# A change to a kernel

A Trainium2 kernel in raw Bass. Each change is traced through the code before it is run; then its result is given, and at the end why.

## The inputs

From the reference program:

~~~python
kernel_name = 'mk_seq_postln_d1_jaxref_r4_702da6'
_drawn_inputs = setup_inputs
def setup_inputs(seed: int=0):
    np.random.seed(seed)
    _w = jnp.asarray
    def _L0_attn_setup():
        import jax, jax.numpy as jnp
        import numpy as np
        B, T, D = (4, 512, 256)
        def ste_sign(x):
            return jax.lax.stop_gradient(jnp.sign(x) - x) + x
        key = jax.random.key(seed)
        kx, kq, kk, kv = jax.random.split(key, 4)
        return {'x': jax.random.normal(kx, (B, T, D), dtype=jnp.float32), 'bv_q': jax.random.normal(kq, (D,), dtype=jnp.float32) * 0.02, 'bv_k': jax.random.normal(kk, (D,), dtype=jnp.float32) * 0.02, 'bv_v': jax.random.normal(kv, (D,), dtype=jnp.float32) * 0.02}
    _L0_attn_in = _L0_attn_setup()
    def _L0_ffn_setup():
        import math
        import jax, jax.numpy as jnp
        import numpy as np
        CAPACITY_FACTOR = 1.25
        key = jax.random.key(seed)
        ks = jax.random.split(key, 5)
        B, S, H, F, E = (4, 1024, 256, 256, 32)
        scale_in = 1.0 / math.sqrt(H)
        scale_mid = 1.0 / math.sqrt(F)
        return {'x': jax.random.normal(ks[0], (B, S, H), dtype=jnp.float32), 'w_router': jax.random.normal(ks[1], (H, E), dtype=jnp.float32) * scale_in, 'w_gate': jax.random.normal(ks[2], (E, H, F), dtype=jnp.float32) * scale_in, 'w_up': jax.random.normal(ks[3], (E, H, F), dtype=jnp.float32) * scale_in, 'w_down': jax.random.normal(ks[4], (E, F, H), dtype=jnp.float32) * scale_mid}
    _L0_ffn_in = _L0_ffn_setup()
    _d = {'L0_attn_x': _L0_attn_in['x'], 'L0_attn_bv_q': _L0_attn_in['bv_q'], 'L0_attn_bv_k': _L0_attn_in['bv_k'], 'L0_attn_bv_v': _L0_attn_in['bv_v'], 'L0_ffn_w_router': _L0_ffn_in['w_router'], 'L0_ffn_w_gate': _L0_ffn_in['w_gate'], 'L0_ffn_w_up': _L0_ffn_in['w_up'], 'L0_ffn_w_down': _L0_ffn_in['w_down']}
    _x0 = _d['L0_attn_x']
    _d['L0_attn_x'] = jax.random.normal(jax.random.fold_in(jax.random.key(seed), 1), (4, 2048, 256), dtype=_x0.dtype)
    del _x0
    return _d
def setup_inputs(seed=0):
    import zlib
    import numpy as np
    out = dict(_drawn_inputs(seed))
    spreads = {}
    factors = {}
    for name, (base, spread) in spreads.items():
        noise = np.random.default_rng([zlib.crc32(name.encode()), seed]).standard_normal(out[name].shape)
        drawn = base * np.exp(spread * noise) if base else spread * noise
        out[name] = jnp.asarray(drawn.astype(out[name].dtype))
    for name, factor in factors.items():
        out[name] = (out[name] * factor).astype(out[name].dtype)
    return out
~~~

## The kernel

This version passes the check below. Parts that the changes do not touch are left out, as marked.

~~~python
from contextlib import ExitStack
import numpy as np
import concourse.bass as bass
from concourse import mybir
ALU = mybir.AluOpType
ACT = mybir.ActivationFunctionType
AX_X = mybir.AxisListType.X
F32 = mybir.dt.float32
F32R = mybir.dt.float32r
BF16 = mybir.dt.bfloat16
U32 = mybir.dt.uint32
P = 128
EPS = 1e-5
MASKED = -30000.0
SKIP = 65536.0
NOBODY = 1 << 20
GT = 4
GQ = GT * P
WRING = 5
SB = 4
PV = SB
SUM = {0: (4, 4), 1: (10, 13), 2: (25, 25), 3: (41, 41)}
STATS = {3: 3, 0: 7, 1: 16, 2: 26}
NORM = {3: (6, 6, 7, 7), 0: (11, 11, 12, 13), 1: (21, 22, 23, 23), 2: (29, 31, 31, 31)}
TURN = {3: 6, 0: 11, 1: 20, 2: 30}
COPY = {3: 8, 0: 16, 1: 27, 2: 33}
ROUTE = {3: 8, 0: 15, 1: 25, 2: 31}
PICK = {3: 9, 0: 19, 1: 27, 2: 34}
COUNT = {3: 9, 0: 18, 1: 27, 2: 34}
EXPS = {3: 12, 0: 20, 1: 29, 2: 38}
PLACE = {3: 12, 0: 23, 1: 31, 2: 38}
GATE = {3: (13, 16), 0: (20, 21), 1: (28, 30), 2: (38, 39)}
AHEAD = (0, 1)
SIGN = {2: 3, 3: 19, 0: 27, 1: 32}
PREP = {2: 3, 3: 16, 0: 25, 1: 34}
QUERY = {2: 6, 3: 19, 0: 30, 1: 39}
KEY = {1: (1, 4), 2: (10, 10), 3: (20, 22), 0: (37, 38)}
VHIGH = {2: 13, 3: 27, 0: 33, 1: 39}
def kernel_body(nc, x, bv_q, bv_k, bv_v, w_router, w_gate, w_up, w_down, out):
    B, T, D = x.shape
    E, _, F = w_gate.shape
    NT = B * T // P
    NG = T // GQ
    DC, FC = D // P, F // P
    N_TOK = B * T
    CAP = -(-5 * N_TOK // (4 * E))
    ROW = D + 2
    CT = -(-CAP // P)
    CFULL = CAP // P
    CREST = CAP - CFULL * P
    SLOTS = E * CAP
    ZR = 2
    assert NG == 4 and DC == 2 and FC == 2 and NT == 64 and CREST > 0 and E == 32
    STEPS = [(g, j) for g in range(NG) for j in range(GT * g + GT)]
    OFF = [0, 4, 12, 24]
    NS = len(STEPS)
    END = [OFF[g] + GT * g + GT for g in range(NG)]
    U = 4
    assert (E - 4) % U == 0
    out_rows = out.rearrange("b t d -> (b t) d")
    buf = nc.dram_tensor("expert_rows", [SLOTS, ROW], F32)
    buf_rows = buf.ap()
    with ExitStack() as ctx:
        def sb(name, shape, dt):
            return ctx.enter_context(nc.sbuf_tensor(name, shape, dt))
        def sem(name):
            return ctx.enter_context(nc.semaphore(name))
        ps = ctx.enter_context(nc.psum_tensor("ps", [P, 8, 512], F32))
# ... lines 69 to 73 left out
        iota_d = sb("iota_d", [P, GT, E], F32)
# ... lines 75 to 93 left out
        small = sb("small", [P, 8, GT], F32)
        xrow = sb("xrow", [P, 2, GT, ROW], F32)
        alone = sb("alone", [P, 2, GT, D], F32)
        x1_t = sb("x1_t", [P, DC, GQ], F32)
        top = sb("top", [P, GT], F32)
        cand = sb("cand", [P, GT, E], F32)
        topd = sb("topd", [P, GT], F32)
        hot = sb("hot", [P, 2, GT + 1, E], BF16)
        below = sb("below", [P, GT, E], F32)
        sg = sb("sg", [P, 2, GT, E], F32)
        quot = sb("quot", [P, GT, E], F32)
        pm = sb("pm", [P, GT, E], F32)
        over = sb("over", [P, GT], F32)
        rt = sb("rt", [P, 6, GT], F32)
        slot = sb("slot", [P, 2, GT], U32)
        raw = xall[:, 0:6 * U, :].rearrange("p (s k) f -> p s k f", k=6)
        w_h, w_l = (v_hl[:, n, 0:4 * 2, :].rearrange("p (s k) f -> p s k f", s=2) for n in range(2))
        r_flat = hl_ring[:, :, :, :].rearrange("p a r t -> p (a r t)")
        XN = DC * CAP
        x_h, x_l = (r_flat[:, n * 2 * XN:(n + 1) * 2 * XN].rearrange("p (s k t) -> p s k t", s=2, t=CAP)
                    for n in range(2))
        HN = FC * CAP
# ... lines 116 to 119 left out
        RO = CT * ROW
# ... lines 121 to 159 left out
        logits_done = sem("logits_done")
        route_step = sem("route_step")
        hot_ready = sem("hot_ready")
        below_ready = sem("below_ready")
        sg_ready = sem("sg_ready")
        counts_done = sem("counts_done")
        pos_read = sem("pos_read")
        seen_ready = sem("seen_ready")
        over_ready = sem("over_ready")
        gate_step = sem("gate_step")
        gate_ready = sem("gate_ready")
        slot_ready = sem("slot_ready")
        tok_step = sem("tok_step")
        alone_ready = sem("alone_ready")
# ... lines 174 to 196 left out
        def atleast(eng, s, value, settle=False):
            if isinstance(value, int) and value <= 0:
                return
            if settle and not isinstance(value, int):
                value = eng.to_reg(value)
                eng.wait_ge(consts, 10)
            eng.wait_ge(s, value)
        block = ctx.enter_context(nc.Block())
        M0, M1 = 6, 7
        RN = 8
        def x1_by_act(G, tiles):
            return G * GT + (min(tiles, GT // 2) if isinstance(G, int) and G == B * NG - 1 else tiles)
        def cols(k):
            g, j = STEPS[k]
            return g, j, max(0, j - GT * g) * P
        @block.sync
        def _(sp):
            def load_x(b, q):
                src = x[b, q * GQ:(q + 1) * GQ, :].rearrange("(i p) d -> p i d", p=P)
                sp.dma_start(xall[:, bass.ds(b * (T // P) + GT * q, GT), :], src).then_inc(x_in[q], 16)
# ... lines 217 to 228 left out
            def store_alone(G, par):
                atleast(sp, alone_ready, G + 1)
                dst = out_rows[bass.ds(G * GQ, GQ), :].rearrange("(i p) d -> p i d", p=P)
                sp.dma_start(dst, alone[:, par, :, :]).then_inc(alone_out[par], 16)
# ... lines 233 to 238 left out
            def load_raw(e, s):
                for n, w in enumerate((w_gate, w_up, w_down)):
                    sp.dma_start(raw[:, s, 2 * n:2 * n + 2, :],
                                 w[e].rearrange("(c p) f -> p c f", p=P)).then_inc(raw_in[s], 16)
            def load_xs(e, s):
                rows = buf_rows[bass.ds(e * CAP, CAP), :]
                sp.dma_start(xs[:, s, 0:CFULL, :],
                             rows[0:CFULL * P, :].rearrange("(i p) w -> p i w", p=P)).then_inc(xs_in[s], 16)
                sp.dma_start(xs[0:CREST, s, CFULL, :], rows[CFULL * P:CAP, :]).then_inc(xs_in[s], 16)
            last = (B - 1) * NG
            for s in range(U):
# ... lines 250 to 273 left out
        def _(pool):
# ... lines 275 to 299 left out
            def values_signed(b, q):
                atleast(pool, x_in[q], (b + 1) * 16, settle=True)
                atleast(pool, v_ready, b * NG + q, settle=True)
                g_.tensor_tensor(v_f32, xall[:, bass.ds(b * (T // P) + GT * q, GT), :],
                                 bv_row[:, :].unsqueeze(1).broadcast_to([P, GT, D]), ALU.mult).then_inc(vs_ready, 1)
            def values_low(b, q):
                sl = slice(GT * q, GT * q + GT)
                atleast(pool, vh_ready, b * NG + q + 1, settle=True)
                g_.tensor_tensor(v_hl[:, 1, sl, :], v_f32, v_hl[:, 0, sl, :].bitcast(F32), ALU.subtract)\
                    .then_inc(v_ready, 1)
            def rstd(G, par):
# ... lines 311 to 314 left out
                var = mv[:, :, 1]
                g_.tensor_scalar(small[:, 0, :], var, EPS, None, ALU.add).then_inc(rstd_step, 1)
                g_.tensor_tensor(small[:, 6, :], mv[:, :, 0], mone[:, :], ALU.mult).then_inc(rstd_step, 1)
                atleast(pool, rstd_step, base + 2, settle=True)
                g_.tensor_tensor(small[:, 1, :], small[:, 0, :], mhalf[:, :], ALU.pow).then_inc(rstd_step, 1)
                atleast(pool, rstd_step, base + 3, settle=True)
                g_.tensor_tensor(small[:, 7, :], small[:, 6, :], small[:, 1, :], ALU.mult).then_inc(rstd_step, 1)
                g_.tensor_tensor(small[:, 2, :], var, small[:, 1, :], ALU.mult).then_inc(rstd_step, 1)
                atleast(pool, rstd_step, base + 5, settle=True)
                g_.tensor_tensor(small[:, 3, :], small[:, 2, :], small[:, 1, :], ALU.mult).then_inc(rstd_step, 1)
                atleast(pool, rstd_step, base + 6, settle=True)
                g_.tensor_scalar(small[:, 4, :], small[:, 3, :], EPS / 4, None, ALU.add).then_inc(rstd_step, 1)
                atleast(pool, rstd_step, base + 7, settle=True)
                g_.tensor_tensor(small[:, 5, :], small[:, 4, :], mhalf[:, :], ALU.pow).then_inc(rstd_step, 1)
            def rows_alone(G, half, par):
                atleast(pool, rstd_step, G * RN + RN, settle=True)
                atleast(pool, x1_ready, x1_by_act(G, GT), settle=True)
                atleast(pool, alone_out[par], half * 16, settle=True)
                g_.tensor_tensor(alone[:, par, :, :], xrow[:, par, :, 0:D],
                                 small[:, 5, :].unsqueeze(2).broadcast_to([P, GT, D]), ALU.mult)\
                    .then_inc(alone_ready, 1)
            def token_numbers(G, par):
                g_.tensor_copy(xrow[:, par, :, D + 1].bitcast(U32), tok[:, :]).then_inc(tok_step, 1)
                atleast(pool, tok_step, G * 2 + 1, settle=True)
                g_.tensor_scalar(tok[:, :], tok[:, :], float(GQ), None, ALU.add).then_inc(tok_step, 1)
                atleast(pool, tok_step, G * 2 + 2, settle=True)
            def scatter(G, par):
                atleast(pool, gate_ready, G + 1, settle=True)
                atleast(pool, slot_ready, G + 1, settle=True)
                for i in range(GT):
                    g_.indirect_dma_start(
                        out=buf_rows, out_offset=bass.IndirectOffsetOnAxis(ap=slot[:, par, i:i + 1], axis=0),
                        in_=xrow[:, par, i, :], in_offset=None, bounds_check=SLOTS - 1,
                        oob_is_err=False).then_inc(scattered[par], 16)
# ... lines 349 to 392 left out
            def numbers(R, n):
                e, p = R * U + n, n % 2
                atleast(pool, xs_in[n % U], 32 * (R + n // U + 1), settle=True)
                if n // 2 > 1 or not isinstance(R, int) or R > 0:
                    atleast(pool, os_out[p], 16 * CT * (R * (U // 2) + n // 2 - 1), settle=True)
                for t, rows in ((slice(0, CFULL), P), (slice(CFULL, CT), CREST)):
                    g_.tensor_copy(ids[0:rows, n % U, t], xs[0:rows, n % U, t, D + 1].bitcast(U32))\
                        .then_inc(ids_half, 1)
                atleast(pool, ids_half, 2 * e + 2, settle=True)
                pool.sem_inc(ids_ready, 1)
            def second_rstd(R, n):
                e, p = R * U + n, n % 2
                atleast(pool, zmv_ready, (e + 1) * CT, settle=True)
                g_.tensor_scalar(zrs[:, p, 0, :], zmv[:, p, :, 1], EPS / 4, None, ALU.add).then_inc(zr_step, 1)
                g_.tensor_tensor(zrs[:, p, 3, :], zmv[:, p, :, 0], mone[:, 0:CT], ALU.mult).then_inc(zr_step, 1)
                atleast(pool, zr_step, 3 * e + 2, settle=True)
                g_.tensor_tensor(zrs[:, p, 1, :], zrs[:, p, 0, :], mhalf[:, 0:CT], ALU.pow)\
                    .then_inc(zr_step, 1)
                atleast(pool, zr_step, 3 * e + 3, settle=True)
                g_.tensor_tensor(zrs[:, p, 2, :], zrs[:, p, 3, :], zrs[:, p, 1, :], ALU.mult)\
                    .then_inc(zrs_ready, 1)
            def store(R, n, tiles=range(CT)):
                e, p = R * U + n, n % 2
                atleast(pool, ids_ready, e + 1, settle=True)
                for t in tiles:
                    atleast(pool, os_ready, e * CT + t + 1, settle=True)
                    rows = P if t < CFULL else CREST
                    g_.indirect_dma_start(
                        out=out_rows, out_offset=bass.IndirectOffsetOnAxis(ap=ids[0:rows, n % U, t:t + 1], axis=0),
                        in_=o_s[0:rows, p, t, :], in_offset=None, bounds_check=N_TOK - 1,
                        oob_is_err=False).then_inc(os_out[p], 16)
# ... lines 424 to 430 left out
            def turn(R, n):
                if n >= 3:
                    store(R, n - 3, range(1))
                if n >= 2:
                    second_rstd(R, n - 2)
                numbers(R, n)
                if n >= 3:
                    store(R, n - 3, range(1, CT))
# ... lines 439 to 446 left out
            RL = (E - 4) // U
# ... lines 448 to 458 left out
        def _(act):
            s_ = nc.scalar
            act.wait_ge(consts, 10)
            s_.activation(spare[:, :], spare[:, :], ACT.Sigmoid).then_inc(table_ready, 1)
            act.wait_ge(small_in, 64)
            s_.activation(bsgn[:, :, :], bvec[:, :, :], ACT.Sign).then_inc(bsgn_ready, 1)
            s_.activation(bv_row[:, :], bv_row[:, :], ACT.Sign).then_inc(bsgn_ready, 1)
            act.wait_ge(bsgn_ready, 2)
            def signs(b, q):
                act.wait_ge(x_in[q], (b + 1) * 16)
                atleast(act, sgn_turned, b * NG + q)
                s_.activation(sgn[:, :, :], xall[:, bass.ds(b * (T // P) + GT * q, GT), :], ACT.Sign)\
                    .then_inc(sgn_ready, 1)
            def values_high(b, q):
                act.wait_ge(vs_ready, b * NG + q + 1)
                atleast(act, pv_done, (b - 1) * NS + OFF[3] + GT * q + GT)
                s_.activation(v_hl[:, 0, GT * q:GT * q + GT, :], v_f32, ACT.Copy).then_inc(vh_ready, 1)
            def keys(b, q, c):
                n = b * NG + q
                act.wait_ge(qt_ready, n + 1)
                s_.activation(k_t[:, c, q * GQ:(q + 1) * GQ], q_t[:, c, q * GQ:(q + 1) * GQ], ACT.Copy,
                              scale=qk_sgn[:, c:c + 1]).then_inc(kt_ready, 1)
            def weights(b, k):
                g, j, lo = cols(k)
                n = b * NS + k
                act.wait_ge(scores_ready, n + 1)
                atleast(act, pv_done, n - WRING + 1)
                s_.activation(hl_ring[:, 0, k % WRING, lo:GQ], ps[:, k % SB, lo:GQ], ACT.Sigmoid, scale=0.25)\
                    .then_inc(ah_ready, 1)
                s_.activation(ps[:, k % SB, lo:GQ], ps[:, k % SB, lo:GQ], ACT.Sigmoid, scale=0.25)\
                    .then_inc(a_ready, 1)
            def normalise(G, turn, par, tiles=range(GT)):
                act.wait_ge(rstd_step, G * RN + 4)
                atleast(act, scattered[par], turn * 16 * GT)
                for i in tiles:
                    s_.activation(xrow[:, par, i, 0:D], res[par][:, i, :], ACT.Identity,
                                  bias=small[:, 7, i:i + 1], scale=small[:, 1, i:i + 1]).then_inc(x1_ready, 1)
            def copy_x1t(G, chunks=range(DC)):
                act.wait_ge(x1_turned, G + 1)
                atleast(act, logits_done, G)
                for c in chunks:
                    s_.activation(x1_t[:, c, :], ps[:, M0 + c, :], ACT.Copy).then_inc(x1t_ready, 1)
            def gates(G):
                act.wait_ge(below_ready, G + 1)
                atleast(act, gate_ready, G)
                s_.activation(sg[:, 0, :, :], below[:, :, :], ACT.Sigmoid).then_inc(sg_ready, 1)
                s_.activation(sg[:, 1, :, :], below[:, :, :], ACT.Sigmoid, scale=-1.0).then_inc(sg_ready, 1)
            def high_weights(R, n):
                e, s, p = R * U + n, n % U, n % 2
                act.wait_ge(raw_in[s], 48 * (R + n // U + 1))
                atleast(act, gu_done, FC * (e - 1))
                atleast(act, wl_ready, e - 1)
                s_.activation(w_h[:, p, :, :], raw[:, s, 0:4, :], ACT.Copy).then_inc(wh_ready, 1)
            def batch(b, first, last):
                for k in range(NS):
# ... lines 514 to 555 left out
            act.wait_ge(table_ready, 1)
            s_.activation(spare[:, :], spare[:, :], ACT.Silu).then_inc(table_ready, 1)
            def high_x(R, n):
                e, p = R * U + n, n % 2
                act.wait_ge(xs_turned, e + 1)
                atleast(act, gu_done, FC * (e - 1))
                atleast(act, xl_ready, e - 1)
                s_.activation(x_h[:, p, :, :], ps[:, 0:DC, 0:CAP], ACT.Copy).then_inc(xh_ready, 1)
            def silu(R, n, f):
                e = R * U + n
                act.wait_ge(gu_done, FC * e + f + 1)
                atleast(act, h_ready, FC * (e - 1) + f + 1)
                s_.activation(act_s[:, f, :], ps[:, 2 + 2 * f, 0:CAP], ACT.Silu).then_inc(silu_ready, 1)
            def second_norm(R, n):
                e, p = R * U + n, n % 2
                act.wait_ge(zrs_ready, e + 1)
                atleast(act, os_out[p], 16 * CT * (R * (U // 2) + n // 2))
                for t in range(CT):
                    rows = P if t < CFULL else CREST
                    s_.activation(o_s[0:rows, p, t, :], z[0:rows, p, t, :], ACT.Identity,
                                  bias=zrs[0:rows, p, 2, t:t + 1], scale=zrs[0:rows, p, 1, t:t + 1])\
                        .then_inc(os_ready, 1)
            def turn(R, n, ahead=True):
                if ahead and n >= 1:
                    high_weights(R, n + 1)
                silu(R, n, 0)
                if ahead:
                    high_x(R, n + 1)
                if n >= 2:
                    second_norm(R, n - 2)
                silu(R, n, 1)
# ... lines 587 to 594 left out
            RL = (E - 4) // U
# ... lines 596 to 600 left out
        def _(pe):
            mm = nc.tensor.matmul
            def keep_warm(n, bank=0, moving=q_t[:, 0, 0:GQ]):
                for _ in range(n):
                    mm(ps[:, bank, 0:moving.shape[-1]], onesb[:, :], moving, start=True, stop=True)
# ... lines 606 to 639 left out
            def turn_signs(b, q):
                n = b * NG + q
                pe.wait_ge(sgn_ready, n + 1)
                o = ps[:, M1, :].bitcast(BF16).rearrange("p (c t) -> p c t", c=DC)
                for c in range(DC):
                    for i in range(GT):
                        last = nc.tensor.transpose(o[:, c, i * P:(i + 1) * P], sgn[:, i, c * P:(c + 1) * P],
                                                   identb[:, :])
                last.then_inc(sgn_turned, 1)
            def turn_x1(G, par):
                for i in range(GT):
                    pe.wait_ge(x1_ready, G * GT + i + 1)
                    for c in range(DC):
                        last = nc.tensor.transpose(ps[:, M0 + c, i * P:(i + 1) * P],
                                                   xrow[:, par, i, c * P:(c + 1) * P], ident[:, :])
                last.then_inc(x1_turned, 1)
            def router(G):
                pe.wait_ge(x1t_ready, DC * (G + 1))
                for i in range(GT):
                    for c in range(DC):
                        last = mm(ps[:, M0, i * E:(i + 1) * E], x1_t[:, c, i * P:(i + 1) * P], w_r[:, c, :],
                                  start=(c == 0), stop=(c == DC - 1))
                last.then_inc(logits_done, 1)
            def counts(G):
                pe.wait_ge(hot_ready, G + 1)
                pe.wait_ge(seen_ready, G + 1)
                rows = hot[:, G % 2, :, :]
                for i in range(GT):
                    o = ps[:, M0, i * E:(i + 1) * E]
                    mm(o, tri[:, :], rows[:, i, :], start=True, stop=False)
                    for h in range(i):
                        mm(o, onesb[:, :], rows[:, h, :], start=False, stop=False)
                    last = mm(o, onesb[:, :], rows[:, GT, :], start=False, stop=True)
                last.then_inc(counts_done, 1)
            def batch(b, first, last):
                for k in range(NS):
# ... lines 676 to 680 left out
                    for g in (3, 0, 1, 2):
                        if g == 3 and first:
                            continue
                        G = (b - 1 if g == 3 else b) * NG + g
                        if k == TURN[g]:
                            prepared = b * NG + 2 + sum(PREP[q] < k for q in (2, 3, 0, 1))
                            if last:
                                prepared = min(prepared, B * NG)
                            atleast(pe, pos_read, G)
                            pe.wait_ge(qt_ready, prepared)
                            turn_x1(G, g % 2)
                        if k == ROUTE[g]:
# ... lines 693 to 714 left out
            G = B * NG - 1
            pe.wait_ge(al_ready, B * NS)
            keep_warm(20)
            pe.wait_ge(pos_read, G)
            for c in range(DC):
                for i in (0, 2, 1, 3):
                    if i < GT // 2:
                        pe.wait_ge(x1_ready, x1_by_act(G, i + 1))
                    else:
                        pe.wait_ge(x1_late, i + 1 - GT // 2)
                    turned = nc.tensor.transpose(ps[:, M0 + c, i * P:(i + 1) * P],
                                                 xrow[:, 1, i, c * P:(c + 1) * P], ident[:, :])
                turned.then_inc(x1_turned, 1)
# ... lines 728 to 731 left out
            def turn_x(R, n):
                e, s = R * U + n, n % U
                pe.wait_ge(xs_in[s], 32 * (R + n // U + 1))
                atleast(pe, xh_ready, e)
                atleast(pe, xl_ready, e)
                for c in range(DC):
                    for t in range(CT):
                        m = P if t < CFULL else CREST
                        last = nc.tensor.transpose(ps[:, c, t * P:t * P + m], xs[0:m, s, t, c * P:(c + 1) * P],
                                                   ident[0:m, 0:m])
                last.then_inc(xs_turned, 1)
            def gate_up(R, n, f):
                e, p = R * U + n, n % 2
                if f == 0:
                    pe.wait_ge(wl_ready, e + 1)
                    pe.wait_ge(xh_ready, e + 1)
                    pe.wait_ge(xl_ready, e + 1)
                atleast(pe, h_ready, FC * (e - 1) + f + 1)
                for u in range(2):
                    o = ps[:, 2 + 2 * f + u, 0:CAP]
                    for c in range(DC):
                        wh = w_h[:, p, 2 * u + c, f * P:(f + 1) * P]
                        wl = w_l[:, p, 2 * u + c, f * P:(f + 1) * P]
                        mm(o, wh, x_h[:, p, c, :], start=(c == 0), stop=False)
                        mm(o, wh, x_l[:, p, c, :], start=False, stop=False)
                        last = mm(o, wl, x_h[:, p, c, :], start=False, stop=(c == DC - 1))
                last.then_inc(gu_done, 1)
            def down(R, n):
                e, s, p = R * U + n, n % U, n % 2
                pe.wait_ge(h_ready, FC * (e + 1))
                pe.wait_ge(raw_in[s], 48 * (R + n // U + 1))
                atleast(pe, z_step, e * CT)
                for t in range(CT):
                    m = P if t < CFULL else CREST
                    o = ps[0:m, 6 + t // 2, (t % 2) * D:(t % 2 + 1) * D]
                    for f in range(FC):
                        last = mm(o, act_h[:, p, f, t * P:t * P + m], raw[:, s, 4 + f, :], start=(f == 0),
                                  stop=(f == FC - 1))
                    last.then_inc(y_done, 1)
            def turn(R, n, ahead=True):
                gate_up(R, n, 0)
                if ahead:
                    turn_x(R, n + 1)
                if n >= 1:
                    down(R, n - 1)
                gate_up(R, n, 1)
            pe.wait_ge(below_ready, B * NG)
            pe.wait_ge(pos_read, B * NG)
            turn_x(0, 0)
            keep_warm(8, bank=M0)
            turn(0, 0)
            turn(0, 1)
# ... lines 784 to 786 left out
            RL = (E - 4) // U
# ... lines 788 to 791 left out
        def _(dve):
            v_ = nc.vector
            dve.wait_ge(bsgn_ready, 1)
            v_.tensor_tensor(qk_sgn[:, :], bsgn[:, 0, :], bsgn[:, 1, :], ALU.mult).then_inc(qksgn_ready, 1)
            v_.memset(hot[:, 0, GT, :], 0.0).then_inc(seen_ready, 1)
            v_.memset(over[:, :], SKIP).then_inc(over_ready, 1)
            dve.wait_ge(over_ready, 1)
            dve.wait_ge(qksgn_ready, 1)
            dve.wait_ge(consts, 10)
            def queries(b, q):
                n = b * NG + q
                dve.wait_ge(sgn_turned, n + 1)
                o = ps[:, M1, :].bitcast(BF16).rearrange("p (c t) -> p c t", c=DC)
                v_.tensor_copy(q_t[:, :, q * GQ:(q + 1) * GQ], o).then_inc(qt_ready, 1)
            def low(b, k):
                g, j, lo = cols(k)
                n = b * NS + k
                r = k % WRING
                dve.wait_ge(ah_ready, n + 1)
                dve.wait_ge(a_ready, n + 1)
                atleast(dve, pv_done, n - WRING + 1)
                v_.tensor_tensor(hl_ring[:, 1, r, lo:GQ], ps[:, k % SB, lo:GQ],
                                 hl_ring[:, 0, r, lo:GQ].bitcast(F32), ALU.subtract).then_inc(al_ready, 1)
            def residual(G, i, done, par):
                dve.wait_ge(pv_done, done)
                atleast(dve, x1_ready, (G - 1) * GT)
                v_.tensor_tensor(res[par][:, i:i + 2, :], ps[:, PV + i // 2, :].rearrange("p (i d) -> p i d", d=D),
                                 xall[:, bass.ds(G * GT + i, 2), :], ALU.add).then_inc(res_ready, 2)
            def row_statistics(G, i, par):
                dve.wait_ge(res_ready, G * GT + i + 2)
                for t in (i, i + 1):
                    v_.bn_stats(stats[:, par, t, :], res[par][:, t, :]).then_inc(stats_step, 1)
            def statistics(G, par):
                row_statistics(G, GT - 2, par)
                dve.wait_ge(stats_step, (G + 1) * GT)
                atleast(dve, rstd_step, G * RN, settle=True)
                for i in range(GT):
                    v_.bn_aggr(mv[:, i, :], stats[:, par, i, :]).then_inc(mv_ready, 1)
            SN = 6
            def pick(G, part):
                base = G * SN
                if part == 0:
                    dve.wait_ge(logits_done, G + 1)
                    logits = ps[:, M0, 0:GT * E].rearrange("p (i e) -> p i e", e=E)
                    v_.tensor_reduce(top[:, :], logits, AX_X, ALU.max).then_inc(route_step, 1)
                    dve.wait_ge(route_step, base + 1)
                    atleast(dve, sg_ready, 2 * G)
                    v_.tensor_tensor(below[:, :, :], logits, top[:, :].unsqueeze(2).broadcast_to([P, GT, E]),
                                     ALU.subtract).then_inc(below_ready, 1)
                    return
                dve.wait_ge(below_ready, G + 1)
                v_.scalar_tensor_tensor(out=cand[:, :, :], in0=below[:, :, :], scalar=0.0, in1=iota_d[:, :, :],
                                        op0=ALU.is_equal, op1=ALU.mult).then_inc(route_step, 1)
                dve.wait_ge(route_step, base + 2)
                v_.tensor_reduce(topd[:, :], cand[:, :, :], AX_X, ALU.max).then_inc(route_step, 1)
                dve.wait_ge(route_step, base + 3)
                v_.tensor_tensor(hot[:, G % 2, 0:GT, :], iota_d[:, :, :],
                                 topd[:, :].unsqueeze(2).broadcast_to([P, GT, E]), ALU.is_equal)\
                    .then_inc(hot_ready, 1)
            def place(G, par):
                base = G * SN + 3
                dve.wait_ge(counts_done, G + 1)
                v_.tensor_tensor(pm[:, :, :], hot[:, G % 2, 0:GT, :],
                                 ps[:, M0, 0:GT * E].rearrange("p (i e) -> p i e", e=E), ALU.mult)\
                    .then_inc(pos_read, 1)
                with nc.allow_low_precision("whole numbers up to 64 are exact"):
                    v_.tensor_reduce(hot[:, 1 - G % 2, GT, :], hot[:, G % 2, :, :].rearrange("p i e -> p e i"), AX_X,
                                     ALU.add).then_inc(seen_ready, 1)
                dve.wait_ge(pos_read, G + 1)
                v_.tensor_reduce(rt[:, 0, :], pm[:, :, :], AX_X, ALU.add).then_inc(route_step, 1)
                dve.wait_ge(route_step, base + 1)
                v_.scalar_tensor_tensor(out=rt[:, 1, :], in0=rt[:, 0, :], scalar=CAP + 0.5, in1=over[:, :],
                                        op0=ALU.is_gt, op1=ALU.mult).then_inc(route_step, 1)
                v_.scalar_tensor_tensor(out=rt[:, 2, :], in0=topd[:, :], scalar=-float(CAP), in1=rt[:, 0, :],
                                        op0=ALU.mult, op1=ALU.add).then_inc(route_step, 1)
                dve.wait_ge(route_step, base + 3)
                v_.scalar_tensor_tensor(out=slot[:, par, :], in0=rt[:, 2, :], scalar=E * CAP - 1.0, in1=rt[:, 1, :],
                                        op0=ALU.add, op1=ALU.add).then_inc(slot_ready, 1)
            def gate(G, par, part):
                if part == 0:
                    dve.wait_ge(sg_ready, 2 * G + 2)
                    v_.reciprocal(quot[:, :, :], sg[:, 1, :, :]).then_inc(gate_step, 1)
                    dve.wait_ge(gate_step, 3 * G + 1)
                    v_.scalar_tensor_tensor(out=quot[:, :, :], in0=quot[:, :, :], scalar=2.0, in1=sg[:, 0, :, :],
                                            op0=ALU.mult, op1=ALU.mult).then_inc(gate_step, 1)
                    return
                dve.wait_ge(gate_step, 3 * G + 2)
                v_.tensor_reduce(rt[:, 3, :], quot[:, :, :], AX_X, ALU.add).then_inc(gate_step, 1)
                dve.wait_ge(gate_step, 3 * G + 3)
                v_.reciprocal(xrow[:, par, :, D], rt[:, 3, :]).then_inc(gate_ready, 1)
            def place_and_gate(G, par):
                base = G * SN + 3
                dve.wait_ge(sg_ready, 2 * G + 2)
                v_.reciprocal(quot[:, :, :], sg[:, 1, :, :]).then_inc(gate_step, 1)
                dve.wait_ge(counts_done, G + 1)
                v_.tensor_tensor(pm[:, :, :], hot[:, G % 2, 0:GT, :],
                                 ps[:, M0, 0:GT * E].rearrange("p (i e) -> p i e", e=E), ALU.mult)\
                    .then_inc(pos_read, 1)
                dve.wait_ge(gate_step, 3 * G + 1)
                v_.scalar_tensor_tensor(out=quot[:, :, :], in0=quot[:, :, :], scalar=2.0, in1=sg[:, 0, :, :],
                                        op0=ALU.mult, op1=ALU.mult).then_inc(gate_step, 1)
                dve.wait_ge(pos_read, G + 1)
                v_.tensor_reduce(rt[:, 0, :], pm[:, :, :], AX_X, ALU.add).then_inc(route_step, 1)
                dve.wait_ge(gate_step, 3 * G + 2)
                v_.tensor_reduce(rt[:, 3, :], quot[:, :, :], AX_X, ALU.add).then_inc(gate_step, 1)
                dve.wait_ge(route_step, base + 1)
                v_.scalar_tensor_tensor(out=rt[:, 1, :], in0=rt[:, 0, :], scalar=CAP + 0.5, in1=over[:, :],
                                        op0=ALU.is_gt, op1=ALU.mult).then_inc(route_step, 1)
                v_.scalar_tensor_tensor(out=rt[:, 2, :], in0=topd[:, :], scalar=-float(CAP), in1=rt[:, 0, :],
                                        op0=ALU.mult, op1=ALU.add).then_inc(route_step, 1)
                dve.wait_ge(gate_step, 3 * G + 3)
                v_.reciprocal(xrow[:, par, :, D], rt[:, 3, :]).then_inc(gate_ready, 1)
                dve.wait_ge(route_step, base + 3)
                v_.scalar_tensor_tensor(out=slot[:, par, :], in0=rt[:, 2, :], scalar=E * CAP - 1.0, in1=rt[:, 1, :],
                                        op0=ALU.add, op1=ALU.add).then_inc(slot_ready, 1)
            def low_weights(R, n):
                e, s, p = R * U + n, n % U, n % 2
                dve.wait_ge(wh_ready, e + 1)
                v_.tensor_tensor(w_l[:, p, :, :], raw[:, s, 0:4, :], w_h[:, p, :, :].bitcast(F32),
                                 ALU.subtract).then_inc(wl_ready, 1)
            def add_pair(b, g, i):
                residual(b * NG + g, i, b * NS + END[g] - GT + i + 2, g % 2)
                if i > 0:
                    row_statistics(b * NG + g, i - 2, g % 2)
            def batch(b, first, last):
                for k in range(NS):
# ... lines 918 to 924 left out
                    for g in (3, 0, 1, 2):
                        if g == 3 and first:
                            continue
                        G = (b - 1 if g == 3 else b) * NG + g
# ... lines 929 to 949 left out
            G = B * NG - 1
# ... lines 951 to 956 left out
            for i in range(GT // 2, GT):
                v_.tensor_scalar(xrow[:, 1, i, 0:D], res[1][:, i, :], mv[:, i, 0:1], small[:, 1, i:i + 1],
                                 ALU.subtract, ALU.mult).then_inc(x1_late, 1)
            dve.wait_ge(x1_turned, G + 2)
            dve.wait_ge(logits_done, G)
            v_.tensor_copy(x1_t[:, 1, :], ps[:, M0 + 1, :]).then_inc(x1t_ready, 1)
            low_weights(0, 1)
            pick(G, 0)
# ... lines 965 to 968 left out
            def low_x(R, n):
                e, p = R * U + n, n % 2
                dve.wait_ge(xh_ready, e + 1)
                atleast(dve, gu_done, FC * (e - 1))
                v_.tensor_tensor(x_l[:, p, :, :], ps[:, 0:DC, 0:CAP], x_h[:, p, :, :].bitcast(F32),
                                 ALU.subtract).then_inc(xl_ready, 1)
            def hidden(R, n, f):
                e, p = R * U + n, n % 2
                dve.wait_ge(silu_ready, FC * e + f + 1)
                atleast(dve, y_done, (e - 1) * CT)
                v_.tensor_tensor(act_h[:, p, f, :], act_s[:, f, :], ps[:, 3 + 2 * f, 0:CAP], ALU.mult)\
                    .then_inc(h_ready, 1)
            def z_statistics(e, t, rows, p):
                dve.wait_ge(z_step, e * CT + t + 1)
                v_.bn_stats(zst[0:rows, t, :], z[0:rows, p, t, :]).then_inc(zst_step, 1)
            def combine(R, n):
# ... lines 985 to 987 left out
                for t in range(CT):
                    rows = P if t < CFULL else CREST
                    dve.wait_ge(y_done, e * CT + min(CT, t // 2 * 2 + 2))
                    v_.scalar_tensor_tensor(out=z[0:rows, p, t, :],
                                            in0=ps[0:rows, 6 + t // 2, (t % 2) * D:(t % 2 + 1) * D],
                                            scalar=xs[0:rows, s, t, D:D + 1], in1=xs[0:rows, s, t, 0:D],
                                            op0=ALU.mult, op1=ALU.add).then_inc(z_step, 1)
                    if t > 0:
                        z_statistics(e, t - 1, P, p)
# ... lines 997 to 1002 left out
            def turn(R, n, ahead=True):
                hidden(R, n, 0)
                if ahead:
                    low_x(R, n + 1)
                if ahead and n >= 1:
                    low_weights(R, n + 1)
                if n >= 1:
                    combine(R, n - 1)
                hidden(R, n, 1)
# ... lines 1012 to 1017 left out
            RL = (E - 4) // U
# ... lines 1019 to 1021 left out
_INS = ["L0_attn_x", "L0_attn_bv_q", "L0_attn_bv_k", "L0_attn_bv_v", "L0_ffn_w_router", "L0_ffn_w_gate",
        "L0_ffn_w_up", "L0_ffn_w_down"]
_OUTS = [((4, 2048, 256), "float32")]
def kernel(**inputs):
# ... lines 1026 to 1031 left out
    for name in _INS:
        a = _np.ascontiguousarray(inputs[name])
        arrays[f"in_{name}_dram"] = a
        args.append(nc.dram_tensor(f"in_{name}_dram", a.shape, _mybir.dt.from_np(a.dtype), kind="ExternalInput").ap())
    for i, (shape, dtype) in enumerate(_OUTS):
        dt = _mybir.dt.from_np(_np.dtype(dtype))
        args.append(nc.dram_tensor(f"out_{i}_dram", shape, dt, kind="ExternalOutput").ap())
# ... lines 1039 to 1043 left out
~~~

## The check

Each version is built for the chip and then run in the instruction-level simulator with its race detector on. The run must end, and the outputs must be finite and agree with the reference within bounds. A version can fail by a data race, a semaphore race, a deadlock, NaN or inf, wrong values, a read of memory that it has not written, or a refusal by the build. The simulator fills memory that was never written with NaN and refuses most reads of bytes that still belong to an earlier tile. The race detector takes semaphore waits and drains, with what follows from them, as order. Queue order serves between TensorE's matmuls and transposes, except in the row-tile case below; on another engine it does not order a compute instruction's write after an earlier compute instruction's read, whatever the distance. It also counts as data races, when nothing orders them, two engines on one PSUM bank and 32-partition quadrant, reads included; two matmuls from different row tiles of one tiling mode into one bank and quadrant; and two Pool instructions in which different Q7 cores both read or both write the same 16 partitions, the cores being counted from each operand's start partition. A wait on an engine's compute instruction covers its earlier compute instructions. Most reads of SBUF or PSUM bytes last written under another tensor's name are refused, padding included.

## Change 1, to the kernel above

~~~diff
--- before.py
+++ after.py
@@ -96,15 +96,13 @@
         alone = sb("alone", [P, 2, GT, D], F32)
         x1_t = sb("x1_t", [P, DC, GQ], F32)
         top = sb("top", [P, GT], F32)
-        cand = sb("cand", [P, GT, E], F32)
         topd = sb("topd", [P, GT], F32)
         hot = sb("hot", [P, 2, GT + 1, E], BF16)
         below = sb("below", [P, GT, E], F32)
         sg = sb("sg", [P, 2, GT, E], F32)
         quot = sb("quot", [P, GT, E], F32)
         pm = sb("pm", [P, GT, E], F32)
-        over = sb("over", [P, GT], F32)
-        rt = sb("rt", [P, 6, GT], F32)
+        rt = sb("rt", [P, 2, GT], F32)
         slot = sb("slot", [P, 2, GT], U32)
         raw = xall[:, 0:6 * U, :].rearrange("p (s k) f -> p s k f", k=6)
         w_h, w_l = (v_hl[:, n, 0:4 * 2, :].rearrange("p (s k) f -> p s k f", s=2) for n in range(2))
@@ -165,7 +163,6 @@
         counts_done = sem("counts_done")
         pos_read = sem("pos_read")
         seen_ready = sem("seen_ready")
-        over_ready = sem("over_ready")
         gate_step = sem("gate_step")
         gate_ready = sem("gate_ready")
         slot_ready = sem("slot_ready")
@@ -204,6 +201,8 @@
         block = ctx.enter_context(nc.Block())
         M0, M1 = 6, 7
         RN = 8
+        logits = ps[:, M0, 0:GT * E].rearrange("p (i e) -> p i e", e=E)
+        own_pos, over = (ps[:, M0, (GT + n) * E:(GT + n) * E + GT] for n in range(2))
         def x1_by_act(G, tiles):
             return G * GT + (min(tiles, GT // 2) if isinstance(G, int) and G == B * NG - 1 else tiles)
         def cols(k):
@@ -686,7 +685,7 @@
                             prepared = b * NG + 2 + sum(PREP[q] < k for q in (2, 3, 0, 1))
                             if last:
                                 prepared = min(prepared, B * NG)
-                            atleast(pe, pos_read, G)
+                            atleast(pe, slot_ready, G)
                             pe.wait_ge(qt_ready, prepared)
                             turn_x1(G, g % 2)
                         if k == ROUTE[g]:
@@ -715,7 +714,7 @@
             G = B * NG - 1
             pe.wait_ge(al_ready, B * NS)
             keep_warm(20)
-            pe.wait_ge(pos_read, G)
+            pe.wait_ge(slot_ready, G)
             for c in range(DC):
                 for i in (0, 2, 1, 3):
                     if i < GT // 2:
@@ -775,8 +774,7 @@
                 if n >= 1:
                     down(R, n - 1)
                 gate_up(R, n, 1)
-            pe.wait_ge(below_ready, B * NG)
-            pe.wait_ge(pos_read, B * NG)
+            pe.wait_ge(slot_ready, B * NG)
             turn_x(0, 0)
             keep_warm(8, bank=M0)
             turn(0, 0)
@@ -794,8 +792,6 @@
             dve.wait_ge(bsgn_ready, 1)
             v_.tensor_tensor(qk_sgn[:, :], bsgn[:, 0, :], bsgn[:, 1, :], ALU.mult).then_inc(qksgn_ready, 1)
             v_.memset(hot[:, 0, GT, :], 0.0).then_inc(seen_ready, 1)
-            v_.memset(over[:, :], SKIP).then_inc(over_ready, 1)
-            dve.wait_ge(over_ready, 1)
             dve.wait_ge(qksgn_ready, 1)
             dve.wait_ge(consts, 10)
             def queries(b, q):
@@ -827,12 +823,11 @@
                 atleast(dve, rstd_step, G * RN, settle=True)
                 for i in range(GT):
                     v_.bn_aggr(mv[:, i, :], stats[:, par, i, :]).then_inc(mv_ready, 1)
-            SN = 6
+            SN = 7
             def pick(G, part):
                 base = G * SN
                 if part == 0:
                     dve.wait_ge(logits_done, G + 1)
-                    logits = ps[:, M0, 0:GT * E].rearrange("p (i e) -> p i e", e=E)
                     v_.tensor_reduce(top[:, :], logits, AX_X, ALU.max).then_inc(route_step, 1)
                     dve.wait_ge(route_step, base + 1)
                     atleast(dve, sg_ready, 2 * G)
@@ -840,32 +835,31 @@
                                      ALU.subtract).then_inc(below_ready, 1)
                     return
                 dve.wait_ge(below_ready, G + 1)
-                v_.scalar_tensor_tensor(out=cand[:, :, :], in0=below[:, :, :], scalar=0.0, in1=iota_d[:, :, :],
-                                        op0=ALU.is_equal, op1=ALU.mult).then_inc(route_step, 1)
+                v_.tensor_tensor(logits, logits, top[:, :].unsqueeze(2).broadcast_to([P, GT, E]),
+                                 ALU.is_equal).then_inc(route_step, 1)
                 dve.wait_ge(route_step, base + 2)
-                v_.tensor_reduce(topd[:, :], cand[:, :, :], AX_X, ALU.max).then_inc(route_step, 1)
+                v_.tensor_tensor(logits, logits, iota_d[:, :, :], ALU.mult).then_inc(route_step, 1)
                 dve.wait_ge(route_step, base + 3)
-                v_.tensor_tensor(hot[:, G % 2, 0:GT, :], iota_d[:, :, :],
+                v_.tensor_reduce(topd[:, :], logits, AX_X, ALU.max).then_inc(route_step, 1)
+                dve.wait_ge(route_step, base + 4)
+                v_.tensor_tensor(hot[:, G % 2, 0:GT, :], logits,
                                  topd[:, :].unsqueeze(2).broadcast_to([P, GT, E]), ALU.is_equal)\
                     .then_inc(hot_ready, 1)
             def place(G, par):
-                base = G * SN + 3
+                base = G * SN + 4
                 dve.wait_ge(counts_done, G + 1)
-                v_.tensor_tensor(pm[:, :, :], hot[:, G % 2, 0:GT, :],
-                                 ps[:, M0, 0:GT * E].rearrange("p (i e) -> p i e", e=E), ALU.mult)\
-                    .then_inc(pos_read, 1)
+                v_.tensor_tensor(pm[:, :, :], hot[:, G % 2, 0:GT, :], logits, ALU.mult).then_inc(pos_read, 1)
                 with nc.allow_low_precision("whole numbers up to 64 are exact"):
                     v_.tensor_reduce(hot[:, 1 - G % 2, GT, :], hot[:, G % 2, :, :].rearrange("p i e -> p e i"), AX_X,
                                      ALU.add).then_inc(seen_ready, 1)
                 dve.wait_ge(pos_read, G + 1)
-                v_.tensor_reduce(rt[:, 0, :], pm[:, :, :], AX_X, ALU.add).then_inc(route_step, 1)
+                v_.tensor_reduce(own_pos, pm[:, :, :], AX_X, ALU.add).then_inc(route_step, 1)
                 dve.wait_ge(route_step, base + 1)
-                v_.scalar_tensor_tensor(out=rt[:, 1, :], in0=rt[:, 0, :], scalar=CAP + 0.5, in1=over[:, :],
-                                        op0=ALU.is_gt, op1=ALU.mult).then_inc(route_step, 1)
-                v_.scalar_tensor_tensor(out=rt[:, 2, :], in0=topd[:, :], scalar=-float(CAP), in1=rt[:, 0, :],
+                v_.tensor_scalar(over, own_pos, CAP + 0.5, SKIP, ALU.is_gt, ALU.mult).then_inc(route_step, 1)
+                v_.scalar_tensor_tensor(out=rt[:, 0, :], in0=topd[:, :], scalar=-float(CAP), in1=own_pos,
                                         op0=ALU.mult, op1=ALU.add).then_inc(route_step, 1)
                 dve.wait_ge(route_step, base + 3)
-                v_.scalar_tensor_tensor(out=slot[:, par, :], in0=rt[:, 2, :], scalar=E * CAP - 1.0, in1=rt[:, 1, :],
+                v_.scalar_tensor_tensor(out=slot[:, par, :], in0=rt[:, 0, :], scalar=E * CAP - 1.0, in1=over,
                                         op0=ALU.add, op1=ALU.add).then_inc(slot_ready, 1)
             def gate(G, par, part):
                 if part == 0:
@@ -876,33 +870,30 @@
                                             op0=ALU.mult, op1=ALU.mult).then_inc(gate_step, 1)
                     return
                 dve.wait_ge(gate_step, 3 * G + 2)
-                v_.tensor_reduce(rt[:, 3, :], quot[:, :, :], AX_X, ALU.add).then_inc(gate_step, 1)
+                v_.tensor_reduce(rt[:, 1, :], quot[:, :, :], AX_X, ALU.add).then_inc(gate_step, 1)
                 dve.wait_ge(gate_step, 3 * G + 3)
-                v_.reciprocal(xrow[:, par, :, D], rt[:, 3, :]).then_inc(gate_ready, 1)
+                v_.reciprocal(xrow[:, par, :, D], rt[:, 1, :]).then_inc(gate_ready, 1)
             def place_and_gate(G, par):
-                base = G * SN + 3
+                base = G * SN + 4
                 dve.wait_ge(sg_ready, 2 * G + 2)
                 v_.reciprocal(quot[:, :, :], sg[:, 1, :, :]).then_inc(gate_step, 1)
                 dve.wait_ge(counts_done, G + 1)
-                v_.tensor_tensor(pm[:, :, :], hot[:, G % 2, 0:GT, :],
-                                 ps[:, M0, 0:GT * E].rearrange("p (i e) -> p i e", e=E), ALU.mult)\
-                    .then_inc(pos_read, 1)
+                v_.tensor_tensor(pm[:, :, :], hot[:, G % 2, 0:GT, :], logits, ALU.mult).then_inc(pos_read, 1)
                 dve.wait_ge(gate_step, 3 * G + 1)
                 v_.scalar_tensor_tensor(out=quot[:, :, :], in0=quot[:, :, :], scalar=2.0, in1=sg[:, 0, :, :],
                                         op0=ALU.mult, op1=ALU.mult).then_inc(gate_step, 1)
                 dve.wait_ge(pos_read, G + 1)
-                v_.tensor_reduce(rt[:, 0, :], pm[:, :, :], AX_X, ALU.add).then_inc(route_step, 1)
+                v_.tensor_reduce(own_pos, pm[:, :, :], AX_X, ALU.add).then_inc(route_step, 1)
                 dve.wait_ge(gate_step, 3 * G + 2)
-                v_.tensor_reduce(rt[:, 3, :], quot[:, :, :], AX_X, ALU.add).then_inc(gate_step, 1)
+                v_.tensor_reduce(rt[:, 1, :], quot[:, :, :], AX_X, ALU.add).then_inc(gate_step, 1)
                 dve.wait_ge(route_step, base + 1)
-                v_.scalar_tensor_tensor(out=rt[:, 1, :], in0=rt[:, 0, :], scalar=CAP + 0.5, in1=over[:, :],
-                                        op0=ALU.is_gt, op1=ALU.mult).then_inc(route_step, 1)
-                v_.scalar_tensor_tensor(out=rt[:, 2, :], in0=topd[:, :], scalar=-float(CAP), in1=rt[:, 0, :],
+                v_.tensor_scalar(over, own_pos, CAP + 0.5, SKIP, ALU.is_gt, ALU.mult).then_inc(route_step, 1)
+                v_.scalar_tensor_tensor(out=rt[:, 0, :], in0=topd[:, :], scalar=-float(CAP), in1=own_pos,
                                         op0=ALU.mult, op1=ALU.add).then_inc(route_step, 1)
                 dve.wait_ge(gate_step, 3 * G + 3)
-                v_.reciprocal(xrow[:, par, :, D], rt[:, 3, :]).then_inc(gate_ready, 1)
+                v_.reciprocal(xrow[:, par, :, D], rt[:, 1, :]).then_inc(gate_ready, 1)
                 dve.wait_ge(route_step, base + 3)
-                v_.scalar_tensor_tensor(out=slot[:, par, :], in0=rt[:, 2, :], scalar=E * CAP - 1.0, in1=rt[:, 1, :],
+                v_.scalar_tensor_tensor(out=slot[:, par, :], in0=rt[:, 0, :], scalar=E * CAP - 1.0, in1=over,
                                         op0=ALU.add, op1=ALU.add).then_inc(slot_ready, 1)
             def low_weights(R, n):
                 e, s, p = R * U + n, n % U, n % 2
~~~

### Trace

1. Hunks in order.
 - Allocations: SBUF `cand` and `over` go, and `rt` shrinks from 6 to 2 rows.
 - Semaphore `over_ready` goes.
 - Three names are added over PSUM bank M0 = 6: `logits` (columns 0:128), `own_pos` (128:132) and `over` (160:164).
 - PE: the two waits on `pos_read` ahead of x1 turns become `slot_ready`, same value G. Before the experts, the waits on `below_ready` and `pos_read` at 16 become `slot_ready` 16.
 - DVE start: the memset of `over` and its wait go.
 - `SN` goes from 6 to 7. In `pick` the local `logits` goes and part 1 becomes compare, multiply, max, compare, the first two in place in bank 6.
 - `place` and `place_and_gate`: base offset 3 becomes 4, the position sum and overflow term go to PSUM, and `rt` rows are renumbered. `gate` uses `rt[:, 1, :]`.

2. Name ranges. `own_pos` is (4+0)*32 = 128 to 132 and `over` is (4+1)*32 = 160 to 164. Both are below 512, so both stay in bank 6 and clear of the 128 count columns. All are views of `ps`, so no second tensor name appears. The generator yields two views for two names. SBUF only shrinks.

3. Count of `route_step`. For G=0, part 0 gives 1, the compare 2 (wait 0+2), the multiply 3 (wait 3) and the max 4 (wait 4). `place` has base 4: the sum gives 5 (wait 5), the overflow term 6 and the `rt[:, 0, :]` line 7 (wait base+3 = 7). G=1 starts at base 7. For G=15, `pick` has base 105 and ends at 109; `place` has base 109 and ends at 112 = 16*7. `place_and_gate` increments the same three times. DVE is the only incrementer printed, and the count agrees throughout.

4. In-place writes in `pick`. Does the compare overwrite logits while an earlier DVE instruction still reads them? The earlier readers are the `top` reduction and the `below` subtraction. Part 1 opens with `dve.wait_ge(below_ready, G + 1)`, an increment from the subtraction itself, and a wait covers earlier DVE instructions. The multiply waits for the compare, the max for the multiply, and the `hot` comparison for the max. The Trainium skill says the DRAIN does not make a same-engine read-after-write safe, so each wait is needed, and each is present.

5. Values of `pick`. Old: `below == 0` times `iota_d`, max, then `iota_d == topd`. New: `logits == top` gives 1 or 0, times `iota_d`, max, then product == `topd`. A losing column now holds 0, so the test would give extra hot entries if `topd` could be 0. The lines that fill `iota_d` are left out. The slot formula, -CAP*topd + pos + E*CAP - 1, addresses expert e's rows at e*CAP + pos - 1 only for topd = E - e, which runs from 32 down to 1. Zero would put the row beyond SLOTS. So the losers' 0 never matches. A tie at the maximum keeps only the larger `iota_d`, as before.

6. Bank 6 between logits and counts. DVE now writes there until the `hot` comparison finishes reading. PE's next printed user is `counts`, whose first line waits `hot_ready` G+1, from that last reader. Could ACT be in the bank? `copy_x1t` reads bank 6, but `router` waits `x1t_ready` before it computes logits and DVE waits `logits_done`, so those reads are over. `gates` reads `below` in SBUF. `turn_signs` uses bank 7, `weights` uses banks 0 to 3 and `residual` uses 4 and 5. No two-engine conflict appears.

7. Bits and group starts. The Trainium skill's PSUM page says that VectorE writes neither set nor clear the written bits, and that a first matmul clears them over the whole bank. `counts` starts each 32-column block with `start=True`, so the leftover products are overwritten, not added to. Block i=1 clears block 0's bits after block 0 is complete, which is harmless. `own_pos` and `over` are written by DVE after `counts_done`, and no matmul accumulates there.

8. `place`. `pm` reads `hot` from SBUF and the counts from PSUM, then increments `pos_read`; the sum into `own_pos` follows the wait on it. `over` and `rt[:, 0, :]` read `own_pos` after base+1. The slot line reads `rt[:, 0, :]` and `over` after base+3, which covers both. The overflow value is (pos > CAP+0.5)*65536, the same number as before.

9. Operand rules. The same page allows one PSUM tensor input per VectorE instruction, since a second reads as zeros. Compare: `logits` with SBUF `top`. Multiply: `logits` with SBUF `iota_d`. Hot: `logits` with `topd`. `pm`: `hot` with `logits`. `rt[:, 0, :]`: `topd` with `own_pos`. Slot: `rt` with `over`. Overflow: `own_pos` alone. None has two. Every PSUM output is fp32, so the 4-byte write rule holds.

10. Release of bank 6 to PE. Does `turn_x1` of the next group overwrite `own_pos` or `over` too early? It writes columns 0:512 of bank 6. For G=4 it waits `slot_ready` >= 4, met by group 3's slot line, the last reader of `over`; earlier DVE reads of `own_pos` are covered. For G=0 the wait is skipped and nothing is pending. For G=15 the explicit wait is 15. The expert phase waits 16 before `keep_warm(8, bank=M0)` and before `down` writes banks 6 and 7. The removed `below_ready` wait is implied by 16 slots.

11. Can the later release deadlock? PE at k=11 (`TURN[0]`) needs group 3's slot, while `PLACE[3]` is 12. The old wait needed `pos_read` from the same `place` call. After `pos_read`, `place` and `place_and_gate` wait only on `pos_read`, `gate_step` and `route_step`, all from DVE instructions already issued. No PE or ACT event enters between the two increments, so no new cycle forms. The batch bodies are partly left out, but this holds wherever the call sits.

12. Removed `over_ready` wait. It also covered the memset of `hot[:, 0, GT, :]`, and the remaining `qksgn_ready` wait is on an earlier instruction. Is the memset now unordered with the first reduction over `hot[:, 0, :, :]`? Group 0's `place` waits `counts_done` 1; PE issued those matmuls after `seen_ready` >= 1, which is the memset. DVE's own `route_step` waits cover it as well.

13. Reuse of small buffers. `rt[:, 0, :]` for G+1 is written after that group's `route_step` waits, which cover the slot line of G. `rt[:, 1, :]` is rewritten after a `gate_step` increment issued later than the reciprocal that read it. `topd` and `top` are rewritten behind the same kind of waits: group G+1's `topd` write follows base+3, well past G's reader. No new write follows an unwaited read.

14. Weighing. No fault was found. The riskiest new access is the slot line's read of `over` in bank 6 against the next transpose into that bank; `atleast(pe, slot_ready, G)` closes it, with its two counterparts at the end. Next is the in-place compare, closed by the `below_ready` wait. What remains open is a left-out line that touches bank 6 or a removed name. The forecast is a pass.

Verdict before the run: it passes the check (chance of passing: 90 in 100).

### Result

The version passed the check.

## Why change 1 passed

A near version failed with a data race:

~~~text
PsumBankConflict: PSUM bank conflict (core 0): Activation READ(ps) and the earlier DVE READ(ps) both use PSUM bank 6, partitions 0-31, and nothing orders them: the earlier instruction is DVE instruction #52 and engine Activation is only synchronized with DVE instructions through #51.
Prior Instruction I-6782 : DVE TensorReduce wait:S[route_step]>=2 out=[dt.float32@topd_set:[[4, 128], [1, 4]]] in=[dt.float32@ps_set+3328:[[4096, 128], [32, 4], [1, 32]]] op=AluOpType.max axis=AxisListType.X  update:S[route_step]++1
[cut]
~~~

From that version to this one (the hunks that bear on the fault; 6 others are left out):

~~~diff
--- before.py
+++ after.py
@@ -99,5 +99,6 @@
         topd = sb("topd", [P, GT], F32)
         hot = sb("hot", [P, 2, GT + 1, E], BF16)
-        sg_minus = sb("sg_minus", [P, GT, E], F32)
+        below = sb("below", [P, GT, E], F32)
+        sg = sb("sg", [P, 2, GT, E], F32)
         quot = sb("quot", [P, GT, E], F32)
         pm = sb("pm", [P, GT, E], F32)
@@ -201,9 +202,6 @@
         M0, M1 = 6, 7
         RN = 8
-        SN = 6
-        def by_expert(n):
-            return ps[:, M0, n * GT * E:(n + 1) * GT * E].rearrange("p (i e) -> p i e", e=E)
-        logits, pos, cand = by_expert(0), by_expert(1), by_expert(2)
-        own_pos, over = (ps[:, M0, 3 * GT * E + n * GT:3 * GT * E + (n + 1) * GT] for n in range(2))
+        logits = ps[:, M0, 0:GT * E].rearrange("p (i e) -> p i e", e=E)
+        own_pos, over = (ps[:, M0, (GT + n) * E:(GT + n) * E + GT] for n in range(2))
         def x1_by_act(G, tiles):
             return G * GT + (min(tiles, GT // 2) if isinstance(G, int) and G == B * NG - 1 else tiles)
@@ -501,8 +499,8 @@
                     s_.activation(x1_t[:, c, :], ps[:, M0 + c, :], ACT.Copy).then_inc(x1t_ready, 1)
             def gates(G):
-                act.wait_ge(route_step, G * SN + 2)
+                act.wait_ge(below_ready, G + 1)
                 atleast(act, gate_ready, G)
-                s_.activation(sg_minus[:, :, :], logits, ACT.Sigmoid, scale=-1.0).then_inc(sg_ready, 1)
-                s_.activation(logits, logits, ACT.Sigmoid).then_inc(sg_ready, 1)
+                s_.activation(sg[:, 0, :, :], below[:, :, :], ACT.Sigmoid).then_inc(sg_ready, 1)
+                s_.activation(sg[:, 1, :, :], below[:, :, :], ACT.Sigmoid, scale=-1.0).then_inc(sg_ready, 1)
             def high_weights(R, n):
                 e, s, p = R * U + n, n % U, n % 2
@@ -834,20 +831,23 @@
                     v_.tensor_reduce(top[:, :], logits, AX_X, ALU.max).then_inc(route_step, 1)
                     dve.wait_ge(route_step, base + 1)
-                    v_.tensor_tensor(logits, logits, top[:, :].unsqueeze(2).broadcast_to([P, GT, E]),
+                    atleast(dve, sg_ready, 2 * G)
+                    v_.tensor_tensor(below[:, :, :], logits, top[:, :].unsqueeze(2).broadcast_to([P, GT, E]),
                                      ALU.subtract).then_inc(below_ready, 1)
                     return
                 dve.wait_ge(below_ready, G + 1)
-                v_.scalar_tensor_tensor(out=cand, in0=logits, scalar=0.0, in1=iota_d[:, :, :],
-                                        op0=ALU.is_equal, op1=ALU.mult).then_inc(route_step, 1)
+                v_.tensor_tensor(logits, logits, top[:, :].unsqueeze(2).broadcast_to([P, GT, E]),
+                                 ALU.is_equal).then_inc(route_step, 1)
                 dve.wait_ge(route_step, base + 2)
-                v_.tensor_reduce(topd[:, :], cand, AX_X, ALU.max).then_inc(route_step, 1)
+                v_.tensor_tensor(logits, logits, iota_d[:, :, :], ALU.mult).then_inc(route_step, 1)
                 dve.wait_ge(route_step, base + 3)
-                v_.tensor_tensor(hot[:, G % 2, 0:GT, :], cand,
+                v_.tensor_reduce(topd[:, :], logits, AX_X, ALU.max).then_inc(route_step, 1)
+                dve.wait_ge(route_step, base + 4)
+                v_.tensor_tensor(hot[:, G % 2, 0:GT, :], logits,
                                  topd[:, :].unsqueeze(2).broadcast_to([P, GT, E]), ALU.is_equal)\
                     .then_inc(hot_ready, 1)
             def place(G, par):
-                base = G * SN + 3
+                base = G * SN + 4
                 dve.wait_ge(counts_done, G + 1)
-                v_.tensor_tensor(pm[:, :, :], hot[:, G % 2, 0:GT, :], pos, ALU.mult).then_inc(pos_read, 1)
+                v_.tensor_tensor(pm[:, :, :], hot[:, G % 2, 0:GT, :], logits, ALU.mult).then_inc(pos_read, 1)
                 with nc.allow_low_precision("whole numbers up to 64 are exact"):
                     v_.tensor_reduce(hot[:, 1 - G % 2, GT, :], hot[:, G % 2, :, :].rearrange("p i e -> p e i"), AX_X,
~~~

Change 1 moves part 1 of `pick` into PSUM bank 6: compare, product, max and `hot` comparison all touch `logits` there. It could most easily have broken against Activation, since `gates(G)` runs alongside part 1. The line that keeps it right is `s_.activation(sg[:, 0, :, :], below[:, :, :], ACT.Sigmoid)` after `act.wait_ge(below_ready, G + 1)`: both sigmoids read and write SBUF.

The near version shows the alternative. Its `gates` waited `route_step >= G * SN + 2`, which is 2 for G=0, and read `logits` in bank 6. That value is met by the `cand` product. The next DVE instruction is the max into `topd`, itself waiting `route_step>=2`. The message names that TensorReduce at ps+3328; 3328 - 6*512 = 256, the start of `cand`. Activation was synchronized only through #51, and the max is #52. The Activation instruction is not printed; likely it is the sigmoid into `sg_minus`.

The deciding rule is in the check, the message and the Trainium skill's PSUM page: two engines on one bank and quadrant conflict, reads and disjoint columns included. On the PE side, `pe.wait_ge(hot_ready, G + 1)` and the `slot_ready` waits keep matmuls and transposes out of the bank.

On a chip. No chip run of this version is shown, and a pass in the simulator leaves that open.

The trace in hindsight. The forecast was right. Step 6 decided it: it lists the engines that can be in bank 6 and closes Activation with "`gates` reads `below` in SBUF", exactly where the near version differs. Steps 10 and 11 close the PE side.

Recounted: `route_step` ends at 7 for G=0 and 112 for G=15; `own_pos` is columns 128 to 132 and `over` 160 to 164.

Step 5 inferred the values of `iota_d` from the slot formula, its fill being left out; the pass supports it. Step 13 leans on the order of calls in the partly hidden batch bodies, while step 11 argues from the printed `place` and `place_and_gate` and holds wherever the call sits; the pass settles that no hang or race arises in the simulator. Step 14 ranked the slot read first, though the near failure was against Activation.

To carry over. When intermediates move from SBUF into a shared PSUM bank, list every engine that can touch any column of that bank during the new accesses, and check that each wait covers the last reader and not just the producer of the value wanted.
